# A change to a kernel

A Trainium2 kernel in raw Bass. Each change is traced through the code before it is run; then its result is given, and at the end why.

## The inputs

From the reference program:

~~~python
kernel_name = 'mk_adaln_attn_ffn_d1_seqx_r4_0b67e6'
~~~

The reference program's inputs, by name, type and shape:

~~~text
x: float32 [32, 64, 512]
itok_B_0_7: int32 [32]
fside_8xS_0: float32 [8, 64]
itok_B_0_6: int32 [32]
L0_cond_weights: float32 [8, 64, 64]
L0_attn_in_proj_w: float32 [2048, 512]
L0_attn_conv1d_w: float32 [1024, 4]
L0_attn_x_proj_w: float32 [160, 1024]
L0_attn_dt_proj_w: float32 [1024, 128]
L0_attn_dt_proj_bias: float32 [1024]
L0_attn_A_log: float32 [1024, 16]
L0_attn_D_param: float32 [1024]
L0_attn_out_proj_w: float32 [512, 1024]
L0_cond2_W: float32 [512, 512]
L0_cond2_A: float32 [8, 16, 512]
L0_cond2_Bm: float32 [8, 512, 16]
L0_cond2_scalings: float32 [8]
L0_ffn_gate_w: float32 [16, 512]
L0_ffn_expert_up_w: float32 [16, 704, 512]
L0_ffn_expert_down_w: float32 [16, 512, 352]
L0_ffn_shared_up_w: float32 [1408, 512]
L0_ffn_shared_down_w: float32 [512, 704]
~~~

## The kernel

This version passes the check below. Parts that the changes do not touch are left out, as marked.

~~~python
from contextlib import ExitStack
import numpy as np
import concourse.bass as bass
from concourse import mybir
from concourse.alu_op_type import AluOpType as ALU
F32, I32 = mybir.dt.float32, mybir.dt.int32
ACT = mybir.ActivationFunctionType
AX = mybir.AxisListType
P = 128
LOG_EXP = "natural_log_exp_and_others"
BATCH, SEQ, DM = 32, 64, 512
TOK = BATCH * SEQ
DIN, NST, RANK, TAPS, SUBJ = 1024, 16, 128, 4, 8
BLK = 512
NBLK = TOK // BLK
BB = BLK // SEQ
TB = BLK // P
KM = DM // P
DT = DIN // P
HALVES = 2
HT = DT // HALVES
STEPS = HALVES * NST
SCANS = STEPS * HT
SUMS = STEPS * TB
RING = 2
BESIDE = [
    [["turn1", "cond0"], ["out0", "dt4"], ["out1"], ["ln4", "out2", "cond1"],
# ... lines 28 to 30 left out
    [["turn0", "x7"], ["z2", "silu1"], ["w0", "z3"], ["rank0", "zsilu0"],
# ... lines 32 to 35 left out
LINE = [pieces for half in BESIDE for pieces in half]
ROWS = BATCH + 2 * BB
CONDS = BB // RING
AHEAD = [f"cond{c}" for c in range(CONDS)] + [f"x{e}" for e in range(DT)] + [
    "silu0", "silu1", "rank0", "rank1", "dt0", "ln0", "bc0", "bc1", "dt1", "ln1", "ct", "dt2", "ln2", "dt3", "ln3"]
AFTER = ["turn1"] + [f"out{i}" for i in range(2 * KM)] + ["xa"] + [
# ... lines 42 to 51 left out
BANKS = 2
BODY = [piece for pieces in LINE for piece in pieces]
def runs(j, piece):
    name, i = name_and_number(piece)
    if j == 0 and (piece == "turn1" or name in OF_LAST_BLOCK):
# ... lines 57 to 60 left out
class Use:
    def __init__(self, uses, by_act):
        self.by_act = by_act
        self.bank = len(uses) % BANKS
        self.last = uses[-BANKS] if len(uses) >= BANKS else None
        uses.append(self)
    def filled(self, full, emptied):
        self.number = full
        self.place = emptied
SECTIONS = [("ahead", 0, AHEAD)]
SECTIONS += [("body", j, [piece for piece in BODY if runs(j, piece)]) for j in range(NBLK)]
SECTIONS += [("after", NBLK, AFTER)]
def uses_by_piece():
    uses, of = [], {}
    full, emptied = 0, {True: 0, False: 0}
    for section, j, pieces in SECTIONS:
        for piece in pieces:
# ... lines 78 to 83 left out
            else:
                of[section, j, piece] = [Use(uses, by_act) for _ in range(HT if name == "turn" else 1)]
# ... lines 86 to 95 left out
class Place:
    def __init__(self, section, j, piece):
        ahead = section == "ahead"
        self.block = 0 if ahead else j + 1 if piece in NEXT else j
        self.uses = USES_OF.get((section, j, piece), [])
        if self.uses:
            use = self.uses[0]
            self.bank = use.bank
            self.full = use.number
            if use.by_act:
# ... lines 106 to 118 stand in the diff
        section, of, piece = STREAM[n - SLOTS]
        if section == "body":
            at = of * STEPS + step_of(piece) + 2
            if at == j * STEPS + m:
                due.append(n)
    return due
ARENA = (("u", DT * BLK), ("delta", DT * BLK), ("h", RING * HT * BLK), ("dbx", HT * BLK), ("xc", DT * BLK),
         ("zs", DT * BLK), ("sp", 2 * RING * BLK))
ARENA_WIDTH = sum(width for _, width in ARENA)
def arena_at(name):
    return sum(width for _, width in ARENA[:[known for known, _ in ARENA].index(name)])
def mamba(nc, ctx, arena, ident, logits, parts, x_pad, itok, cond_w, cond_b, rows_d, in_wT, xp_wT, dt_wT, out_wT, chan, ident_d,
          mix_d, bt_d, x1_d, x2_d, x2T_d):
    NCH = NST + TAPS + 2
    A0, W0, DTB, DSK = 0, NST, NST + TAPS, NST + TAPS + 1
    def sb(name, shape, dt=F32):
        return ctx.enter_context(nc.sbuf_tensor(name, shape, dt))
    def ps(name, shape):
        return ctx.enter_context(nc.psum_tensor(name, shape, F32))
    def sem(name):
        return ctx.enter_context(nc.semaphore(name))
    def in_arena(name, width=None):
        at = arena_at(name)
        return arena[:, at:at + (width or dict(ARENA)[name])]
    wt = sb("wt", [P, SLOTS, KM, P])
    w_xp = sb("w_xp", [P, DT, RANK + 2 * NST])
    w_dt = sb("w_dt", [RANK, DIN])
    b_T = sb("b_T", [NADAPT * LRANK, DM])
# ... lines 147 to 150 left out
    a_neg = sb("a_neg", [P, DT, NST])
# ... lines 152 to 154 left out
    hid = sb("hid", [P, RING, KM, BLK])
    xpad = sb("xpad", [P, RING, BB, SEQ + TAPS - 1])
    skip = sb("skip", [P, DT, BLK])
    rank = sb("rank", [RANK, BLK])
    c_next = sb("c_next", [P, TB, NST])
    c_now = sb("c_now", [P, TB, NST])
    b_all = sb("b_all", [P, RING, BLK])
# ... lines 162 to 172 stand in the diff
    delta = in_arena("delta").rearrange("p (d t) -> p d t", d=DT)
    h = in_arena("h").rearrange("p (s d t) -> p s d t", s=RING, d=HT)
    dbx = in_arena("dbx").rearrange("p (d t) -> p d t", d=HT)
    xc = in_arena("xc").rearrange("p (d t) -> p d t", d=DT)
    zs = in_arena("zs").rearrange("p (d t) -> p d t", d=DT)
    sp_e, sp_w = [in_arena("sp")[:, i * RING * BLK:(i + 1) * RING * BLK].rearrange("p (s t) -> p s t", s=RING)
                  for i in range(2)]
    da = [ps(f"da{i}", [P, BLK]) for i in range(RING)]
    hT = [ps(f"hT{t}", [P, HT * P]) for t in range(TB)]
    banks = [ps(f"bank{i}", [P, BLK]) for i in range(BANKS)]
    const_in = sem("const_in")
    mix_in = sem("mix_in")
    wt_full = [sem(f"wt_full{s}") for s in range(SLOTS)]
# ... lines 186 to 193 left out
    x2_stored = [sem(f"x2_stored{s}") for s in range(RING)]
# ... lines 195 to 207 left out
    bank_full = sem("bank_full")
# ... lines 209 to 217 left out
    delta_step = sem("delta_step")
    u_ready = sem("u_ready")
    da_full = sem("da_full")
    dbx_made = sem("dbx_made")
# ... lines 222 to 230 stand in the diff
    row_w = u[0:ROWS].rearrange("p d t -> p (d t)")[:, 0:SEQ * SEQ]
    x_blk = x_pad.rearrange("(k b) c f -> k b c f", b=BB)
    x_rows = x_pad.rearrange("b c f -> (b c) f").rearrange("(k t p) f -> k t p f", t=TB, p=P)
    x1_rows = x1_d.rearrange("(k t p) f -> k t p f", t=TB, p=P)
    x2_rows = x2_d[0:TOK].rearrange("(k t p) f -> k t p f", t=TB, p=P)
    with nc.Block() as block:
        @block.sync
        def _(sp):
            def load_b(j, m):
# ... lines 240 to 242 left out
                row = bt_d[bass.ds(j, 1), m % NST, :]
                sp.dma_start(b_all[:, m % RING, :], row.broadcast_to([P, BLK])).then_inc(b_full[m % RING], 16)
            def load_tile(n):
                section, j, piece = STREAM[n]
                name, i = name_and_number(piece)
                if n >= SLOTS:
                    sp.wait_ge(bank_full, Place(*STREAM[n - SLOTS]).full + 1)
                if name == "x":
                    tile = in_wT[:, :, i * P:(i + 1) * P]
                elif name == "z":
                    tile = in_wT[:, :, DIN + i * P:DIN + (i + 1) * P]
                elif name == "out":
                    tile = out_wT[:, i % 2 * HT:i % 2 * HT + HT, i // 2 * P:(i // 2 + 1) * P]
                elif name == "xa":
# ... lines 257 to 259 left out
                sp.dma_start(wt[:, n % SLOTS], tile).then_inc(wt_full[n % SLOTS], 16)
# ... lines 261 to 266 left out
            def store_x1(section, j, t):
                sp.wait_ge(act_emptied, Place(section, j, f"xr{t}").act + 1)
                sp.dma_start(x1_rows[j, t], res[:, t, :]).then_inc(x1_stored, 16)
            def store_x2T(section, j):
                sp.wait_ge(act_emptied, Place(section, j, f"w{KM - 1}").act + 1)
                sp.dma_start(x2T_d[j - 1], x2T[:]).then_inc(x2T_stored, 16)
            def store_x2(section, j, t):
                sp.wait_ge(act_emptied, Place(section, j, f"row{t}").act + 1)
                sp.dma_start(x2_rows[j - 1, t], x2_sb[:, t % RING, :]).then_inc(x2_stored[t % RING], 16)
# ... lines 276 to 281 left out
            for n in range(SLOTS):
# ... lines 283 to 287 left out
            sp.dma_start(b_T[:], mix_d["b_T"]).then_inc(mix_in, 16)
# ... lines 289 to 291 left out
            for n in range(SLOTS, SLOTS + DT):
                load_tile(n)
            for j in range(NBLK):
                for m in range(STEPS):
# ... lines 296 to 300 left out
                    for t in range(TB if j else 0):
                        if m == step_of(f"xr{t}") + 2:
                            store_x1("body", j, t)
                    if j and m == step_of(f"w{KM - 1}") + 2:
                        store_x2T("body", j)
                    for t in range(TB if j else 0):
                        if m == step_of(f"row{t}") + 2:
                            store_x2("body", j, t)
# ... lines 309 to 312 left out
            for n in range(SLOTS, len(STREAM)):
                if STREAM[n - SLOTS][0] == "after":
# ... lines 315 to 322 left out
            for s in range(RING):
                sp.wait_ge(x2_stored[s], 16 * TB // RING * NBLK)
        @block.tensor
        def _(pe):
            def take(at, i=0):
                use = at.uses[i]
                if use.last is not None:
                    pe.wait_ge(act_emptied if use.last.by_act else dve_emptied, use.last.place + 1)
                return banks[use.bank]
            def cond(at, c):
# ... lines 333 to 338 left out
                mm.then_inc(bank_full, 1)
            def tile_of(section, j, piece):
                n = TILE_OF[section, j, piece]
                pe.wait_ge(wt_full[n % SLOTS], 16 * (n // SLOTS + 1))
                return wt[:, n % SLOTS]
            def in_proj(section, j, at, piece):
                bank = take(at)
                if piece == "x0":
                    pe.wait_ge(act_emptied, Place(section, j, f"cond{CONDS - 1}").act + 1)
# ... lines 348 to 351 left out
                mm.then_inc(bank_full, 1)
            def rank_proj(at, part):
                bank = banks[at.bank]
                pe.wait_ge(xc_ready, at.block * HALVES + part + 1)
# ... lines 356 to 359 left out
                if part == 1:
                    mm.then_inc(bank_full, 1)
            def bc_proj(at, part):
                bank = banks[at.bank]
                if part == 0:
                    take(at)
                for d in range(part * HT, part * HT + HT):
                    mm = nc.tensor.matmul(bank[0:2 * NST, :], w_xp[:, d, RANK:], xc[:, d, :],
                                          start=(d == 0), stop=(d == DT - 1))
                if part == 1:
                    mm.then_inc(bank_full, 1)
            def turn_bc(section, j, at):
                bank = take(at)
                pe.wait_ge(act_emptied, Place(section, j, "bc0").act + 1)
                for t in range(TB):
                    mm = nc.tensor.matmul(bank[:, t * 2 * NST:(t + 1) * 2 * NST], bc[:, t * P:(t + 1) * P],
                                          ident[0:2 * NST, 0:2 * NST], start=True, stop=True)
                mm.then_inc(bank_full, 1)
            def dt_proj(section, j, at, d):
                bank = take(at)
                if d == 0:
                    pe.wait_ge(act_emptied, Place(section, j, "rank0").act + 1)
# ... lines 382 to 388 stand in the diff
                        mm = nc.tensor.transpose(bank[:, t * P:(t + 1) * P], yacc[:, t, d * P:(d + 1) * P], ident[:])
                    mm.then_inc(bank_full, 1)
            def out_proj(section, j, at, i):
                f, part = divmod(i, 2)
                bank = banks[at.bank]
# ... lines 394 to 401 left out
                if part == 1:
# ... lines 403 to 406 left out
                    mm.then_inc(bank_full, 1)
            def x1_row(section, j, at, t):
                bank = take(at)
                pe.wait_ge(act_emptied, Place(section, j, f"out{2 * KM - 1}").act + 1)
                for k in range(KM):
                    mm = nc.tensor.transpose(bank[:, k * P:(k + 1) * P], x1T[:, k, t * P:(t + 1) * P], ident[:])
                mm.then_inc(bank_full, 1)
            def adapters(section, j, at):
                bank = take(at)
                pe.wait_ge(act_emptied, Place(section, j, f"out{2 * KM - 1}").act + 1)
# ... lines 417 to 419 left out
                mm.then_inc(bank_full, 1)
            def mixed(section, j, at, e):
                bank = take(at)
                w = tile_of(section, j, f"w{e}")
# ... lines 424 to 430 stand in the diff
                for k in range(KM):
                    mm = nc.tensor.transpose(bank[:, k * P:(k + 1) * P], x2T[:, k, t * P:(t + 1) * P], ident[:])
                mm.then_inc(bank_full, 1)
            def gate_logits(section, j, at):
                bank = take(at)
                pe.wait_ge(act_emptied, Place(section, j, f"w{KM - 1}").act + 1)
# ... lines 437 to 440 left out
                mm.then_inc(bank_full, 1)
            def piece_of(section, j, piece):
                at = Place(section, j, piece)
# ... lines 444 to 446 left out
                elif name in ("x", "z"):
                    in_proj(section, j, at, piece)
                elif name == "rank":
                    rank_proj(at, i)
                elif name == "bc":
                    bc_proj(at, i)
                elif name == "ct":
                    turn_bc(section, j, at)
                elif name == "dt":
                    dt_proj(section, j, at, i)
                elif name == "turn":
                    turn(at, i)
                elif name == "out":
                    out_proj(section, j, at, i)
                elif name == "xr":
                    x1_row(section, j, at, i)
                elif name == "xa":
                    adapters(section, j, at)
                elif name == "w":
                    mixed(section, j, at, i)
                elif name == "row":
                    x2_row(section, j, at, i)
                elif name == "lg":
# ... lines 470 to 477 stand in the diff
                    mm.then_inc(hT_full, 1)
            pe.wait_ge(const_in, 32)
            pe.wait_ge(ones_set, 1)
            for piece in AHEAD:
# ... lines 482 to 485 left out
            for j in range(NBLK):
                for m in range(STEPS):
                    mine = [piece for piece in at_step(j, m) if name_and_number(piece)[0] in EMPTIED]
                    for piece in mine[:1]:
                        piece_of("body", j, piece)
                    turn_h(j, m, range(0, TB // 2))
                    for piece in mine[1:]:
                        piece_of("body", j, piece)
# ... lines 494 to 497 left out
        def _(act):
            def load_x(block, c):
                x_rows = x_blk[bass.ds(block + 1, 1), c * RING:(c + 1) * RING].rearrange("o s c f -> c (o s) f")
                act.dma_start(x_in[0:SEQ, :, :], x_rows).then_inc(x_full, 16)
                w_rows = rows_d[bass.ds(block * BB + c * RING, RING)].rearrange("s (c l) -> c s l", l=SEQ)
                act.dma_start(w_sel[:], w_rows).then_inc(x_full, 16)
            def cond(at, c):
                act.wait_ge(bank_full, at.full + 1)
                rows = slice(c * RING * SEQ, (c + 1) * RING * SEQ)
                nc.scalar.copy(hid[:, at.block % RING, :, rows].rearrange("p k (s l) -> p s k l", s=RING),
                               banks[at.bank][:].rearrange("p (s k l) -> p s k l", s=RING, k=KM)).then_inc(act_emptied, 1)
                if c + 1 < CONDS:
                    load_x(at.block, c + 1)
                elif at.block + 1 < NBLK:
                    load_x(at.block + 1, 0)
            def conv_in(section, at, e):
                act.wait_ge(bank_full, at.full + 1)
# ... lines 515 to 521 left out
                rows = banks[at.bank][:].rearrange("p (b l) -> p b l", b=BB)
                nc.scalar.copy(xpad[:, e % RING, :, TAPS - 1:], rows)
                nc.scalar.mul(xc[:, e, :], banks[at.bank][:], ch[:, e, W0 + TAPS - 1:W0 + TAPS]).then_inc(act_emptied, 1)
            def silu_x(at, half):
                mine = slice(half * HT, half * HT + HT)
                act.wait_ge(conv_step, (at.block * DT + half * HT + HT) * (TAPS - 1))
                nc.scalar.activation(xc[:, mine, :], xc[:, mine, :], ACT.Silu).then_inc(xc_ready, 1)
                nc.scalar.preload_act_table_set(LOG_EXP)
            def silu_z(j, half):
                mine = slice(half * HT, half * HT + HT)
                act.wait_ge(act_emptied, Place("body", j, f"z{half * HT + HT - 1}").act + 1)
                nc.scalar.activation(zs[:, mine, :], zs[:, mine, :], ACT.Silu).then_inc(zs_ready, 1)
                nc.scalar.preload_act_table_set(LOG_EXP)
            def skips(j, at, i):
                for e in (2 * i, 2 * i + 1):
                    if i == 0:
                        if j:
                            act.wait_ge(bank_full, Place("body", j, "out7").full + 1)
                        act.wait_ge(xc_ready, (at.block + 1) * HALVES)
                    nc.scalar.mul(skip[:, e, :], xc[:, e, :], ch[:, e, DSK:DSK + 1]).then_inc(skip_ready, 1)
            def rank_out(at):
                act.wait_ge(bank_full, at.full + 1)
                nc.scalar.copy(rank[:], banks[at.bank][:]).then_inc(act_emptied, 1)
            def bc_out(at):
                act.wait_ge(bank_full, at.full + 1)
                act.wait_ge(x1_stored, max(at.block - 1, 0) * 16 * TB)
                nc.scalar.copy(bc, banks[at.bank][0:2 * NST, :]).then_inc(act_emptied, 1)
                act.wait_ge(act_emptied, at.act + 1)
                act.dma_start(bt_d[bass.ds(at.block, 1)].rearrange("o n t -> (o n) t"), bc[0:NST, :]).then_inc(bt_stored, 16)
            def softplus(section, at, d):
                bias = ch[:, d, DTB:DTB + 1]
                s = d % RING
                act.wait_ge(bank_full, at.full + 1)
                if section == "body" or d >= RING:
                    act.wait_ge(corr_ready, at.block * DT + d - RING + 1)
                if section == "body":
                    act.wait_ge(da_full, at.block * SCANS - (SCANS // HALVES if d < HT else 0) + 1)
                nc.scalar.activation(sp_e[:, s, :], banks[at.bank][:], ACT.Abs, bias=bias).then_inc(sp_step, 1)
                nc.scalar.activation(delta[:, d, :], banks[at.bank][:], ACT.Relu, bias=bias).then_inc(act_emptied, 1)
                act.wait_ge(sp_step, at.block * (2 * DT) + 2 * d + 1)
                nc.scalar.activation(sp_e[:, s, :], sp_e[:, s, :], ACT.Exp, scale=-1.0).then_inc(sp_step, 1)
            def log1p(section, at, d):
                s = d % RING
                act.wait_ge(sp_step, at.block * (2 * DT) + 2 * d + 2)
                if section == "body" or d >= RING:
                    act.wait_ge(delta_step, at.block * (2 * DT) + 2 * (d - RING) + 1)
                if section == "body":
                    act.wait_ge(dbx_made, at.block * SCANS + DBX0 - (SCANS // HALVES if d < HT else 0))
                nc.scalar.activation(sp_w[:, s, :], sp_e[:, s, :], ACT.Identity, bias=1.0)
                nc.scalar.activation(u[:, d, :], sp_e[:, s, :], ACT.Ln, bias=1.0).then_inc(sp_ready, 1)
            def z_out(at, e):
                act.wait_ge(bank_full, at.full + 1)
# ... lines 574 to 578 left out
                nc.scalar.copy(zs[:, e, :], banks[at.bank][:]).then_inc(act_emptied, 1)
            def x1_out(at, f):
                act.wait_ge(bank_full, at.full + 1)
                nc.scalar.copy(x1T[:, f, :], banks[at.bank][:]).then_inc(act_emptied, 1)
            def x1_row_out(at, t):
                act.wait_ge(bank_full, at.full + 1)
                nc.scalar.copy(res[:, t, :], banks[at.bank][:]).then_inc(act_emptied, 1)
            def mixed_out(at, e):
                act.wait_ge(bank_full, at.full + 1)
                act.wait_ge(x2T_stored, 16 * (at.block - 1))
                nc.scalar.copy(x2T[:, e, :], banks[at.bank][:]).then_inc(act_emptied, 1)
            def x2_row_out(at, t):
                act.wait_ge(bank_full, at.full + 1)
                act.wait_ge(x2_stored[t % RING], 16 * (TB // RING * (at.block - 1) + t // RING))
                nc.scalar.copy(x2_sb[:, t % RING, :], banks[at.bank][:]).then_inc(act_emptied, 1)
            def logits_out(at):
                act.wait_ge(bank_full, at.full + 1)
                nc.scalar.copy(logits[:, at.block - 1].rearrange("p t e -> p (t e)"), banks[at.bank][:, 0:TB * EXP]) \
                    .then_inc(act_emptied, 1)
            def piece_of(section, j, piece):
                at = Place(section, j, piece)
# ... lines 600 to 602 left out
                elif name == "x":
                    conv_in(section, at, i)
                elif name == "silu":
                    silu_x(at, i)
                elif name == "zsilu":
                    silu_z(j, i)
                elif name == "skip":
                    skips(j, at, i)
                elif name == "rank" and i == 1:
                    rank_out(at)
                elif name == "bc" and i == 1:
                    bc_out(at)
                elif name == "dt":
                    softplus(section, at, i)
                elif name == "ln":
                    log1p(section, at, i)
                elif name == "z":
                    z_out(at, i)
                elif name == "out" and i % 2:
                    x1_out(at, i // 2)
                elif name == "xr":
                    x1_row_out(at, i)
                elif name == "w":
                    mixed_out(at, i)
                elif name == "row":
                    x2_row_out(at, i)
                elif name == "lg":
                    logits_out(at)
            def decay(j, g, n, i):
                m = g * NST + n
                d = g * HT + i
                if n == 0:
                    act.wait_ge(delta_step, j * (2 * DT) + 2 * d + 2)
                act.wait_ge(scan_done, j * SCANS + HT * m + i + 1 + SCAN0 - RING)
                rows = delta[:, d, :].rearrange("p (b l) -> p b l", b=BB)
# ... lines 638 to 643 stand in the diff
            nc.scalar.activation(a_neg[:], ch[:, :, A0:A0 + NST], ACT.Exp).then_inc(a_step, 1)
            act.wait_ge(a_step, 1)
            nc.scalar.mul(a_neg[:], a_neg[:], -1.0).then_inc(a_step, 1)
            act.wait_ge(rows_stored, 32)
            load_x(0, 0)
            act.wait_ge(set_up, N_SET)
            act.wait_ge(a_step, 2)
            for piece in AHEAD:
                piece_of("ahead", 0, piece)
            for j in range(NBLK):
# ... lines 654 to 659 stand in the diff
                                piece_of("body", j, piece)
            for piece in AFTER:
                if name_and_number(piece)[0] not in EMPTIED_BY_DVE:
                    piece_of("after", NBLK, piece)
            act.wait_ge(act_emptied, Place("after", NBLK, "lg").act + 1)
# ... lines 665 to 667 left out
        def _(dve):
            def conv(at, e):
                dve.wait_ge(act_emptied, at.act + 1)
                out = xc[:, e, :].rearrange("p (b l) -> p b l", b=BB)
                for k in range(TAPS - 1):
                    if k:
                        dve.wait_ge(conv_step, at.block * ((TAPS - 1) * DT) + (TAPS - 1) * e + k)
                    nc.vector.scalar_tensor_tensor(out=out, in0=xpad[:, e % RING, :, k:k + SEQ],
                                                   scalar=ch[:, e, W0 + k:W0 + k + 1], in1=out,
                                                   op0=ALU.mult, op1=ALU.add).then_inc(conv_step, 1)
            def correct(at, d):
                s = d % RING
                dve.wait_ge(sp_ready, at.block * DT + d + 1)
                nc.vector.scalar_tensor_tensor(out=sp_w[:, s, :], in0=sp_w[:, s, :], scalar=-1.0, in1=sp_e[:, s, :],
                                               op0=ALU.add, op1=ALU.subtract, reverse1=True).then_inc(corr_ready, 1)
            def c_out(section, at):
                dve.wait_ge(bank_full, at.full + 1)
                if section == "body":
                    dve.wait_ge(c_copied, at.block)
                both = banks[at.bank][:, 0:TB * 2 * NST].rearrange("p (t n) -> p t n", t=TB)
                nc.vector.tensor_copy(c_next[:], both[:, :, NST:]).then_inc(dve_emptied, 1)
            def make_u(at, d):
                dve.wait_ge(delta_step, at.block * (2 * DT) + 2 * d + 2)
                dve.wait_ge(xc_ready, at.block * HALVES + d // HT + 1)
                nc.vector.tensor_tensor(u[:, d, :], delta[:, d, :], xc[:, d, :], ALU.mult).then_inc(u_ready, 1)
            def add_skip(at, half, i):
                d = half * HT + i
                dve.wait_ge(skip_ready, at.block * DT + (0 if half else d + 1) + SKIP0)
                dve.wait_ge(bank_full, at.full + i + 1)
                nc.vector.tensor_tensor(skip[:, d, :], banks[at.uses[i].bank][:], skip[:, d, :], ALU.add).then_inc(dve_emptied, 1)
                if half:
                    dve.wait_ge(zs_ready, at.block * HALVES)
                    dve.wait_ge(dve_emptied, at.dve + i + 1)
                    nc.vector.tensor_tensor(skip[:, d, :], skip[:, d, :], zs[:, d, :], ALU.mult).then_inc(y_ready[1], 1)
# ... lines 702 to 709 stand in the diff
                dve.wait_ge(mix_in, 16 * MIX_CONSTS)
                nc.vector.tensor_copy(ids_f, ids_i).then_inc(mask_step, 1)
                dve.wait_ge(mask_step, 1)
                nc.vector.tensor_scalar(mask[:], ids_f, row_scale[:, 0:1], row_scale[:, 1:2], ALU.is_equal, ALU.mult) \
# ... lines 714 to 723 left out
            def piece_of(section, j, piece):
                at = Place(section, j, piece)
# ... lines 726 to 728 left out
                elif name == "ln":
                    correct(at, i)
                elif name == "ct":
                    c_out(section, at)
                elif name == "xa":
                    masked(at)
# ... lines 735 to 757 stand in the diff
            nc.vector.memset(x_in[SEQ:SEQ + 1, :, :], 1.0).then_inc(ones_set, 1)
            dve.wait_ge(set_up, N_SET)
            for piece in AHEAD:
                piece_of("ahead", 0, piece)
                if piece.startswith("ln"):
                    make_u(Place("ahead", 0, piece), name_and_number(piece)[1])
# ... lines 764 to 770 stand in the diff
                    for i in range(HT):
                        scan(j, g, n, i)
                        if n == 0:
                            turned = f"turn{1 - g}"
                            if not runs(j, turned):
                                continue
                            if i == RING - 1:
                                add_skip(Place("body", j, turned), 1 - g, 0)
                            if i >= RING:
                                add_skip(Place("body", j, turned), 1 - g, i - 1)
                        elif i % RING == RING - 1:
                            for t in range(i - RING + 1, i + 1):
                                add_state(j, g, n - 1, t)
                    if n == 0 and runs(j, turned):
                        add_skip(Place("body", j, turned), 1 - g, HT - 1)
                    for piece in at_step(j, m):
                        if name_and_number(piece)[0] in ("ct", "xa"):
                            piece_of("body", j, piece)
                    if m:
                        for piece in at_step(j, m - 1):
                            if name_and_number(piece)[0] in ("x", "ln"):
                                piece_of("body", j, piece)
                    if m >= 2:
                        for piece in at_step(j, m - 2):
                            if piece.startswith("ln"):
                                make_u(Place("body", j, piece), name_and_number(piece)[1])
                    if n == NST - 1:
                        for t in range(TB):
                            add_state(j, g, n, t)
                for piece in at_step(j, STEPS - 2):
                    if piece.startswith("ln"):
                        make_u(Place("body", j, piece), name_and_number(piece)[1])
            for i in range(HT):
                add_skip(Place("after", NBLK, "turn1"), 1, i)
# ... lines 805 to 808 left out
        def _(pool):
            def finish_delta(at, d):
                pool.wait_ge(corr_ready, at.block * DT + d + 1)
                nc.gpsimd.tensor_tensor(u[:, d, :], u[:, d, :], sp_w[:, d % RING, :], ALU.add).then_inc(delta_step, 1)
                pool.wait_ge(delta_step, at.block * (2 * DT) + 2 * d + 1)
                nc.gpsimd.tensor_tensor(delta[:, d, :], delta[:, d, :], u[:, d, :], ALU.add).then_inc(delta_step, 1)
            def gate(j, d):
                at = Place("body", j, "turn0")
                pool.wait_ge(zs_ready, at.block * HALVES + 1)
                pool.wait_ge(dve_emptied, at.dve + d + 1)
                nc.gpsimd.tensor_tensor(skip[:, d, :], skip[:, d, :], zs[:, d, :], ALU.mult).then_inc(y_ready[0], 1)
            def piece_of(section, j, piece):
                name, i = name_and_number(piece)
                if name == "ln":
                    finish_delta(Place(section, j, piece), i)
                elif name == "gate":
                    gate(j, i)
            def inflow(j, g, n, i):
                m = g * NST + n
                d = g * HT + i
                if n == 0:
                    pool.wait_ge(u_ready, j * DT + d + 1)
                if i == 0:
                    pool.wait_ge(b_full[m % RING], j * (16 * STEPS // RING) + 16 * (m // RING + 1))
# ... lines 833 to 838 stand in the diff
                                             in_offset=bass.IndirectOffsetOnAxis(ap=itok_sb[:, 0:1], axis=0)) \
                    .then_inc(row_w_full, 16)
            pool.sem_inc(dbx_made, DBX0)
            pool.sem_inc(y_ready[0], Y0)
            pool.wait_ge(set_up, N_SET)
            for piece in AHEAD:
                piece_of("ahead", 0, piece)
            for j in range(NBLK):
# ... lines 847 to 852 stand in the diff
                            due = due + [piece for later in range(m - behind + 1, STEPS) for piece in at_step(j, later)]
                        for piece in due:
                            if piece.startswith(name):
                                piece_of("body", j, piece)
            raw = [hid[:, s].rearrange("p k t -> p (k t)")[:, 0:2 * SPAD] for s in range(RING)]
            def load_raw(i):
                nc.gpsimd.dma_start(raw[i % RING], parts["raw"][i]).then_inc(ahead_full[i % RING], 16)
            pool.wait_ge(bank_full, Place("body", NBLK - 1, f"z{DT - 1}").full + 1)
            load_raw(0)
            pool.wait_ge(hT_full, NBLK * SUMS)
# ... lines 863 to 875 left out
NADAPT, LRANK = 8, 16
EXP, GROUPS, TOP_GROUPS, TOP = 16, 4, 2, 4
# ... lines 878 to 883 left out
TILES = TOK // P
# ... lines 885 to 901 left out
def product(nc, out, lhs, rhs, first, last):
# ... lines 903 to 905 left out
    return nc.tensor.matmul(out, lhs_lo, rhs_hi, start=False, stop=last)
# ... lines 907 to 911 left out
def rank(nc, dve, keep):
# ... lines 913 to 927 left out
    yield follows(nc.vector.tensor_reduce(total[:], sc[:], AX.X, ALU.add))
# ... lines 929 to 933 left out
    own = g_top[:].unsqueeze(3).broadcast_to([P, TILES, GROUPS, GROUPS])
    dve.wait_ge(keep["tri_in"], 32)
    yield follows(nc.vector.tensor_tensor(g_more[:], other, own, ALU.is_gt))
    yield follows(nc.vector.tensor_tensor(g_tie[:], other, own, ALU.is_equal))
    yield follows(nc.vector.tensor_tensor(g_tie[:], g_tie[:], tri_g[:].unsqueeze(1).broadcast_to([P, TILES, GROUPS, GROUPS]), ALU.mult))
    yield follows(nc.vector.tensor_tensor(g_more[:], g_more[:], g_tie[:], ALU.add))
    yield follows(nc.vector.tensor_reduce(g_rank[:], g_more[:], AX.X, ALU.add))
    yield follows(nc.vector.tensor_scalar(g_rank[:], g_rank[:], float(TOP_GROUPS), None, ALU.is_lt))
    yield follows(nc.vector.tensor_tensor(by_group, by_group, g_rank[:].unsqueeze(3).broadcast_to([P, TILES, GROUPS, PER_GROUP]), ALU.mult))
    for j in range(NBLK):
        mine = sc[:, j * TB:(j + 1) * TB, :]
        other = mine.unsqueeze(2).broadcast_to([P, TB, EXP, EXP])
        own = mine.unsqueeze(3).broadcast_to([P, TB, EXP, EXP])
        yield follows(nc.vector.tensor_tensor(e_more[:], other, own, ALU.is_gt))
        yield follows(nc.vector.tensor_tensor(e_tie[:], other, own, ALU.is_equal))
# ... lines 949 to 965 left out
def shared(nc, keep, x1_d, x2_d, x2T_d, d, up_d, dn_d, out_d):
    ctx = ExitStack()
    def sb(name, shape, dt=F32):
        return ctx.enter_context(nc.sbuf_tensor(name, shape, dt))
    def ps(name, shape):
        return ctx.enter_context(nc.psum_tensor(name, shape, F32))
    def sem(name):
        return ctx.enter_context(nc.semaphore(name))
# ... lines 974 to 993 left out
    before = sb("before", [P, EXP, TILES])
# ... lines 995 to 1053 left out
    with ctx, nc.Block() as block:
# ... lines 1055 to 1146 left out
        def _(dve):
# ... lines 1148 to 1152 left out
            def expert(j, last=False):
# ... lines 1154 to 1173 left out
                for t in range(TB):
# ... lines 1175 to 1177 left out
                    nc.vector.tensor_tensor(res[:, t, :], yp[t % RING][:], res[:, t, :], ALU.add).then_inc(y_out, 1)
# ... lines 1179 to 1233 left out
            def list_out():
                dve.wait_ge(picks_summed, CHUNKS)
                lists = keep["lists"]
                nc.vector.tensor_scalar(lists[:, :, 0], list_ps[:, 0:LIST_TILES], pad_row_f[:, 0:1], None, ALU.add).then_inc(listed, 1)
# ... lines 1238 to 1275 left out
        def _(pool):
# ... lines 1277 to 1280 left out
            for s in range(RING):
                pool.sem_inc(gathers, 1)
# ... lines 1283 to 1286 left out
def experts(nc, keep, up_d, dn_d, x2_d, out_d):
    ctx = ExitStack()
    def sb(name, shape, dt=F32):
        return ctx.enter_context(nc.sbuf_tensor(name, shape, dt))
    def ps(name, shape):
        return ctx.enter_context(nc.psum_tensor(name, shape, F32))
    def sem(name):
        return ctx.enter_context(nc.semaphore(name))
# ... lines 1295 to 1320 left out
    added = sem("added")
# ... lines 1322 to 1361 left out
    with ctx, nc.Block() as block:
        @block.sync
        def _(sp):
# ... lines 1365 to 1380 left out
            for r in range(RING):
                sp.sem_inc(slots_full[r], 16)
            for r in range(RING, TILES_AHEAD):
                load_slots(r, r)
            sp.sem_inc(w_full[0], 32)
            for r in range(1, WSEMS):
                load_weights(r, r)
            def tile(j, r):
                i = j * TURN + r
                sp.wait_ge(added, 16 * (i + 2))
# ... lines 1391 to 1393 left out
            def last_steps(count):
                sp.wait_ge(added, 16 * (count + LAG + 1))
# ... lines 1396 to 1402 left out
        def _(pe):
# ... lines 1404 to 1442 left out
            pe.sem_inc(y_full, 1)
# ... lines 1444 to 1462 left out
        def _(act):
# ... lines 1464 to 1480 left out
            act.sem_inc(y_out, Y0)
            act.sem_inc(silu_done, 1)
# ... lines 1483 to 1490 left out
            def tile(j, r):
# ... lines 1492 to 1499 left out
                act.wait_ge(added, 16 * (i + 1))
                nc.scalar.mul(y[:, r % YS, :], yp[r % RING][:], slots[:, r, 1:2].bitcast(F32)).then_inc(y_out, 1)
            run_tiles(act, tile)
        @block.vector
        def _(dve):
# ... lines 1505 to 1534 left out
            dve.sem_inc(a_done, 1)
            dve.sem_inc(aT_out, 1)
            dve.sem_inc(gate_ready, 1)
            dve.sem_inc(up_ready, 1)
            dve.sem_inc(dn_ready, 1)
# ... lines 1540 to 1569 left out
        def _(pool):
            def gather(s, r, loaded, turned):
# ... lines 1572 to 1574 left out
                pool.sem_inc(gathers, 1)
# ... lines 1576 to 1578 left out
            def add_rows(r):
                nc.gpsimd.indirect_dma_start(out=out_d, out_offset=bass.IndirectOffsetOnAxis(ap=slots[:, r % LISTS, 0:1], axis=0),
                                             in_=y[:, r % YS, :], in_offset=None, compute_op=ALU.add).then_inc(added, 16)
            def add(i, r):
                pool.wait_ge(y_out, i + Y0 - LAG + 1)
                pool.wait_ge(added, i * 16 + 16)
                pool.sem_inc(scatters, 1)
# ... lines 1586 to 1704 left out
~~~

## The check

Each version is built for the chip and then run in the instruction-level simulator with its race detector on. The run must end, and the outputs must be finite and agree with the reference within bounds. A version can fail by a data race, a semaphore race, a deadlock, NaN or inf, wrong values, a read of memory that it has not written, or a refusal by the build. The simulator fills memory that was never written with NaN and refuses most reads of bytes that still belong to an earlier tile. The race detector takes semaphore waits and drains, with what follows from them, as order. Queue order serves between TensorE's matmuls and transposes, except in the row-tile case below; on another engine it does not order a compute instruction's write after an earlier compute instruction's read, whatever the distance. It also counts as data races, when nothing orders them, two engines on one PSUM bank and 32-partition quadrant, reads included; two matmuls from different row tiles of one tiling mode into one bank and quadrant; and two Pool instructions in which different Q7 cores both read or both write the same 16 partitions, the cores being counted from each operand's start partition. A wait on an engine's compute instruction covers its earlier compute instructions. Most reads of SBUF or PSUM bytes last written under another tensor's name are refused, padding included.

## Change 1, to the kernel above

~~~diff
--- before.py
+++ after.py
@@ -106,13 +106,24 @@
                 self.act = use.place
             else:
                 self.dve = use.place
+SHIFTED = (2, 3)
+SHIFTED_STATES = NST - 2
+def shifted(m, t):
+    return t in SHIFTED and m % NST < SHIFTED_STATES
+def sums_by_dve(j, m, t):
+    own = [(k, tile) for k in range(STEPS) for tile in range(TB) if not shifted(k, tile)]
+    return j * len(own) + sum(at <= (m, t) for at in own)
+def scaled_by_act(j, m):
+    return j * HALVES * SHIFTED_STATES + m // NST * SHIFTED_STATES + min(m % NST + 1, SHIFTED_STATES)
+def added_states(j, m):
+    return scaled_by_act(j, m) - (j * HALVES + m // NST + 1)
 def turned_bc(block):
     return Place("ahead", 0, "ct") if block == 0 else Place("body", block - 1, "ct")
 STREAMED = {"x", "z", "out", "xa", "w"}
 STREAM = [(section, j, piece) for section, j, pieces in SECTIONS for piece in pieces
           if name_and_number(piece)[0] in STREAMED]
 TILE_OF = {use: n for n, use in enumerate(STREAM)}
-SLOTS = 6
+SLOTS = 5
 def tiles_due(j, m):
     due = []
     for n in range(SLOTS, len(STREAM)):
@@ -162,11 +173,12 @@
     yacc = sb("yacc", [P, TB, HT * P])
     res = sb("res", [P, TB, DM])
     x1T = sb("x1T", [P, KM, BLK])
-    xam = sb("xam", [NADAPT * LRANK, BLK])
     x2T = sb("x2T", [P, KM, BLK])
     x2_sb = sb("x2_sb", [P, RING, DM])
     bc = res[0:2 * NST, 0, :]
     row_b = x1T[0:ROWS, 0, 0:SEQ]
+    xam = x2_sb[:, 1, :]
+    stage = sb("stage", [P, len(SHIFTED), HT * P])
     ids_i = x2_sb[:, 0, 0:BATCH].bitcast(I32)
     ids_f = x2_sb[:, 0, BATCH:2 * BATCH]
     u = in_arena("u").rearrange("p (d t) -> p d t", d=DT)
@@ -222,9 +234,12 @@
     scan_done = sem("scan_done")
     hT_full = sem("hT_full")
     sum_done = sem("sum_done")
+    scaled = {t: sem(f"scaled{t}") for t in SHIFTED}
+    added = {t: sem(f"state_added{t}") for t in SHIFTED}
     c_copied = sem("c_copied")
     y_ready = [sem(f"y_ready{half}") for half in range(HALVES)]
-    DBX0, SCAN0, SUM0 = RING * HT, HT, TB
+    DBX0, SCAN0 = RING * HT, HT
+    ADDED = 16
     SKIP0, Y0 = 1, HT
     MIX_CONSTS = 4
     N_SET = 3
@@ -382,7 +397,7 @@
                 nc.tensor.matmul(bank[:], w_dt[:, d * P:(d + 1) * P], rank[:], start=True, stop=True) \
                     .then_inc(bank_full, 1)
             def turn(at, half):
-                pe.wait_ge(sum_done, at.block * SUMS + SUM0 + (0 if half else SUMS // HALVES))
+                pe.wait_ge(sum_done, sums_by_dve(at.block - 1, STEPS - 1, TB - 1) if half else sums_by_dve(at.block, NST - 1, TB - 1))
                 for d in range(HT):
                     bank = take(at, d)
                     for t in range(TB):
@@ -424,7 +439,7 @@
                 for k in range(KM):
                     nc.tensor.matmul(bank[:], w[:, k, :], x1T[:, k, :], start=(k == 0), stop=False)
                 pe.wait_ge(dve_emptied, Place(section, j, "xa").dve + 1)
-                nc.tensor.matmul(bank[:], b_T[:, e * P:(e + 1) * P], xam[:], start=False, stop=True).then_inc(bank_full, 1)
+                nc.tensor.matmul(bank[:], b_T[:, e * P:(e + 1) * P], xam, start=False, stop=True).then_inc(bank_full, 1)
             def x2_row(section, j, at, t):
                 bank = take(at)
                 pe.wait_ge(act_emptied, Place(section, j, f"w{KM - 1}").act + 1)
@@ -470,8 +485,12 @@
                     gate_logits(section, j, at)
             def turn_h(j, m, tiles):
                 pe.wait_ge(scan_done, j * SCANS + SCAN0 + HT * (m + 1))
+                last = (j, m - 1) if m else (j - 1, STEPS - 1)
                 for t in tiles:
-                    pe.wait_ge(sum_done, j * SUMS + TB * m + t + 1)
+                    if last[0] >= 0 and shifted(last[1], t):
+                        pe.wait_ge(scaled[t], scaled_by_act(*last))
+                    elif last[0] >= 0:
+                        pe.wait_ge(sum_done, sums_by_dve(*last, t))
                     for d in range(HT):
                         mm = nc.tensor.transpose(hT[t][:, d * P:(d + 1) * P], h[:, m % RING, d, t * P:(t + 1) * P],
                                                  ident[:])
@@ -638,6 +657,18 @@
                 out = da[i % RING][:].rearrange("p (b l) -> p b l", b=BB)
                 nc.scalar.activation(out[:, :, 1:], rows[:, :, 1:], ACT.Exp, scale=a_neg[:, d, n:n + 1]) \
                     .then_inc(da_full, 1)
+            def scale_state(j, m, t):
+                n = m % NST
+                act.wait_ge(hT_full, j * SUMS + TB * m + t + 1)
+                if n == 0:
+                    act.wait_ge(c_copied, j + 1)
+                    if m or j:
+                        act.wait_ge(bank_full, Place("body", j, "turn0" if m else "turn1").uses[-1].number + 1)
+                    out = yacc[:, t, :]
+                else:
+                    act.wait_ge(added[t], ADDED * (added_states(j, m) - 1))
+                    out = stage[:, SHIFTED.index(t), :]
+                nc.scalar.mul(out, hT[t][:], c_now[:, t, n:n + 1]).then_inc(scaled[t], 1)
             act.sem_inc(skip_ready, SKIP0)
             nc.scalar.preload_act_table_set(LOG_EXP)
             act.wait_ge(const_in, 32)
@@ -654,6 +685,9 @@
                 for m in range(STEPS):
                     for i in range(HT):
                         decay(j, *divmod(m, NST), i)
+                        for t in SHIFTED:
+                            if m >= 2 and shifted(m - 2, t) and i == t - SHIFTED[0] + 1:
+                                scale_state(j, m - 2, t)
                         if m and i % RING == RING - 1:
                             mine = [piece for piece in at_step(j, m - 1) if name_and_number(piece)[0] not in EMPTIED_BY_DVE | {"gate"}]
                             for piece in (mine[:1] if i == RING - 1 else mine[1:]):
@@ -702,8 +736,9 @@
             def masked(at):
                 b = at.block - 1
                 dve.wait_ge(mask_step, 2)
+                dve.wait_ge(x2_stored[1], 16 * TB // RING * b)
                 dve.wait_ge(bank_full, at.full + 1)
-                nc.vector.tensor_tensor(xam[:].rearrange("p (b l) -> p b l", b=BB), banks[at.bank][:].rearrange("p (b l) -> p b l", b=BB),
+                nc.vector.tensor_tensor(xam.rearrange("p (b l) -> p b l", b=BB), banks[at.bank][:].rearrange("p (b l) -> p b l", b=BB),
                                         mask[:, b * BB:(b + 1) * BB].unsqueeze(2).broadcast_to([P, BB, SEQ]),
                                         ALU.mult).then_inc(dve_emptied, 1)
             def make_mask():
@@ -735,23 +770,29 @@
             def scan(j, g, n, i):
                 m = g * NST + n
                 at = j * SCANS + HT * m + i
+                if i == 0 and j * SUMS + TB * (m - 1) > 0:
+                    dve.wait_ge(hT_full, j * SUMS + TB * (m - 1))
                 dve.wait_ge(da_full, at + 1)
                 dve.wait_ge(dbx_made, at + DBX0 + 1)
                 nc.vector.tensor_tensor_scan(h[:, n % RING, i, :], da[i % RING][:], dbx[:, i, :], 0.0,
                                              ALU.mult, ALU.add).then_inc(scan_done, 1)
             def add_state(j, g, n, t):
-                at = j * SUMS + TB * (g * NST + n) + t
+                m = g * NST + n
+                if shifted(m, t):
+                    return
                 scalar = c_now[:, t, n:n + 1]
-                dve.wait_ge(hT_full, at + 1)
+                dve.wait_ge(hT_full, j * SUMS + TB * m + t + 1)
                 if n == 0:
                     dve.wait_ge(c_copied, j + 1)
                     nc.vector.tensor_scalar(yacc[:, t, :], hT[t][:], scalar, None, ALU.mult).then_inc(sum_done, 1)
                 else:
-                    dve.wait_ge(sum_done, at + SUM0 - TB + 1)
+                    if shifted(m - 1, t):
+                        dve.wait_ge(added[t], ADDED * added_states(j, m - 1))
+                    else:
+                        dve.wait_ge(sum_done, sums_by_dve(j, m - 1, t))
                     nc.vector.scalar_tensor_tensor(out=yacc[:, t, :], in0=hT[t][:], scalar=scalar, in1=yacc[:, t, :],
                                                    op0=ALU.mult, op1=ALU.add).then_inc(sum_done, 1)
             dve.sem_inc(scan_done, SCAN0)
-            dve.sem_inc(sum_done, SUM0)
             for s in range(RING):
                 nc.vector.memset(da[s][:].rearrange("p (b l) -> p b l", b=BB)[:, :, 0:1], 0.0).then_inc(set_up, 1)
             nc.vector.memset(xpad[:, :, :, 0:TAPS - 1], 0.0).then_inc(set_up, 1)
@@ -764,7 +805,10 @@
             make_mask()
             for j in range(NBLK):
                 dve.wait_ge(dve_emptied, turned_bc(j).dve + 1)
-                dve.wait_ge(sum_done, j * SUMS + SUM0)
+                if j:
+                    dve.wait_ge(sum_done, sums_by_dve(j - 1, STEPS - 1, TB - 1))
+                    for t in SHIFTED:
+                        dve.wait_ge(scaled[t], scaled_by_act(j - 1, STEPS - 1))
                 nc.vector.tensor_copy(c_now[:], c_next[:]).then_inc(c_copied, 1)
                 for m in range(STEPS):
                     g, n = divmod(m, NST)
@@ -833,6 +877,10 @@
                 pool.wait_ge(scan_done, j * SCANS + HT * m + i + 1)
                 nc.gpsimd.tensor_tensor(dbx[:, i, :], u[:, d, :], b_all[:, m % RING, :], ALU.mult) \
                     .then_inc(dbx_made, 1)
+            def add_shifted(j, m, t):
+                pool.wait_ge(scaled[t], scaled_by_act(j, m))
+                nc.gpsimd.dma_start(out=yacc[:, t, :], in_=stage[:, SHIFTED.index(t), :], accum_op=ALU.add) \
+                    .then_inc(added[t], ADDED)
             pool.wait_ge(itok_in, 16)
             for table, rows in ((cond_w, row_w), (cond_b, row_b)):
                 nc.gpsimd.indirect_dma_start(out=rows, out_offset=None, in_=table,
@@ -847,6 +895,9 @@
                 for m in range(STEPS):
                     for i in range(HT):
                         inflow(j, *divmod(m, NST), i)
+                    for t in SHIFTED:
+                        if m >= 2 and (m - 2) % NST and shifted(m - 2, t):
+                            add_shifted(j, m - 2, t)
                     for behind, name in ((1, "gate"), (2, "ln")):
                         due = at_step(j, m - behind) if m >= behind else []
                         if m == STEPS - 1:
~~~

### Trace

1. Hunks in order.
 - Helpers: `SHIFTED=(2,3)`, `SHIFTED_STATES=14`, `sums_by_dve`, `scaled_by_act`, `added_states`; `SLOTS` 6 to 5.
 - `xam` becomes `x2_sb[:, 1, :]`; new `stage` [128, 2, 512] fp32.
 - New semaphores `scaled[2,3]`, `added[2,3]`; `SUM0` goes.
 - PE: waits in `turn` and `turn_h`; `xam` operand.
 - ACT: `scale_state` reads `hT[2]`, `hT[3]`, writes `yacc` or `stage`.
 - DVE: new wait in `masked`, in `scan` (`hT_full`), in `add_state`, before the `c_now` copy.
 - Pool: `add_shifted`, an accumulating DMA from `stage` to `yacc`.

2. Counts. `own` has 28 states with 2 tiles and 4 states with 4: 56+16 = 72 per block. `scaled_by_act(j,m)` gives 1 at (0,0), 14 at (0,13), 14 at (0,15), 15 at (0,16), 28 at (0,31), 29 at (1,0). `added_states` is 26j+13g+n: 0 at (0,0), 1 at (0,1), 13 at (0,13), 13 at (0,16), 14 at (0,17), 26 at (0,29). ACT issues at step m the state m-2, so m=31 issues state 29, the last shifted one of the block; nothing is left over. Pool skips n=0 by `(m - 2) % NST` and issues 13 adds per half. The counts agree.

3. DVE's `sum_done` order. At step m it does state m-1, t=0,1 after i=1 and t=2,3 after i=3; at n=15 also state m, all t. That is rising (m,t), as `sums_by_dve` counts. `turn` half 0 waits up to (block,15,3), half 1 for 72*block. Both end in state 15, which DVE still does on all four tiles. The counter starts at 0 now, and the printed waits have no `SUM0` left.

4. Is `yacc[:, 2]` ordered? n=0: ACT writes it after `bank_full` of the last `turn` use, so PE has read the old sums; for m=16 that is `turn0`, for m=0 and j>0 `turn1`, and for j=0 none is needed. n=1: ACT writes `stage`, Pool waits `scaled[t] >= 2`, which covers the n=0 write too, then the DMA adds. n=2: ACT first waits `added[t] >= 16*(2-1)`, so the n=1 DMA has fully landed; Pool's wait on `scaled` 3 then orders DMA 2 after DMA 1. The Trainium skill's DMA page warns that an accumulate holds nothing between its read and write, and that when two DMAs in flight share one semaphore, a wait for the first one's count can pass before it has fully landed; here only one per tile is ever in flight. Closed.

5. Is `stage` overwritten early at a half's start? State 17: wait `16*(14-1)` = 208 = all adds of half 0. State 1 of block 1: `added_states` = 27, wait 16*26. Closed.

6. PSUM `hT[t]`. PE writes state m in t=2,3 after `scaled` for state m-1 if that was shifted, otherwise after `sum_done`. State 14 waits `scaled` 14, state 15 and state 16 wait for DVE's counts. ACT and DVE both wait `hT_full` for their own state, so they never read one bank together. The four `hT` tensors are 2 KiB each, one bank each. Closed.

7. `h` ring. DVE used to learn from its own sums that the transposes were finished; now it would not for every tile. The added wait is `hT_full >= j*SUMS + TB*(m-1)`. At m=2: 4, i.e. state 0, the one in slot 0. At m=17: 64, states 0..15, covering state 15. At j=1, m=0: 124, through state 30. For m=0,1 of block 0 nothing has been read. Closed.

8. `c_now`. ACT waits `c_copied >= j+1` at n=0 and its later instructions follow that. DVE rewrites `c_now` after its own 72*j sums and after `scaled[t] >= 28*j`. The copy is ordered after every ACT read.

9. Deadlock around the four engines. At step m, DVE's scan 0 needs `hT_full` for state m-2. PE's t=3 there needs `scaled` of m-3, from ACT at step m-1, i=2. That needs decay (m-1,2), so scan (m-1,0), earlier on DVE; and `added` of state m-4, from Pool at step m-2 after its inflows, which need scans of m-3. All point backwards. At step 15, DVE's sum of state 14 needs `added` of 13; Pool issues it at step 15 after inflow (15,3), which needs scan (14,3); ACT's scale of 13 sits behind decay (15,2), which needs scan (15,0), already issued. No cycle.

10. Side pieces in that ring. Pool now does `finish_delta` for step s after `add_shifted(s)`, which needs ACT step s+2, i=2. ACT's `log1p(d)` waits for `delta_step` of d-2. A cycle would need `ln(d)` to be in the same step as `ln(d-2)`, or to be ACT's first piece of the very next step after it. There are 8 `ln` pieces per block, four of them in AHEAD order, and `ln4` shares step 3 with nothing like it; the remaining schedule lines are left out. ACT pieces that need `conv_step` or `corr_ready` need DVE work one step back, which DVE finishes before it reaches the new `hT_full` wait. DVE's `make_u` of step m-2 waits on Pool's step m, behind ACT's i=2, which depends on no later DVE work. At step 31, Pool issues add 29 before the trailing `ln` work, so DVE's sum of state 30 is served. No printed line closes a cycle.

11. `xam` in `x2_sb` slot 1. Writer DVE waits `x2_stored[1] >= 32*b`: for body j=1, b=0; for j=2, 32, both odd-tile stores of block 0; in the after section 96. PE reads it in `w0..w3`. ACT's `row1` overwrites it after `bank_full` for `row1`, which PE issues after the `w` pieces (`x2_row` waits `w3` emptied, and matmuls complete in program order as the Trainium skill's TensorE page states). `ids_i`, `ids_f` lie in slot 0. The shape is [128,512], the same as before, and the tensor name is shared by all accessors. Closed.

12. `SLOTS=5`. Initial loads 0..4, then n=5..12 wait for the ahead uses 0..7 (`x0..x7`). Body loads are issued at step_of(n-5)+2. A block has 29 tiles in 32 steps; at the printed density of two per step, tile n is used at least 2 steps after tile n-5, and SP's tile loads and its stores at step m wait for pieces of about two steps back. In the after section, 13 tiles: the last load waits on `out7`. `wt_full[n % 5]` has one load in flight per slot. The full step list is left out.

13. Space and legality. SBUF: stage +4096 bytes, `xam` -2048, one `wt` slot -2048: net 0. Semaphores: +4, -1. ACT reads PSUM fp32, writes SBUF with a [P,1] fp32 scale. The accumulating DMA is issued from GpSimd, SBUF to SBUF, fp32 both sides, no PSUM; the Trainium skill ties accumulation to SWDGE, which this is. All of `yacc[:, t, :]` is written by the n=0 product before any add reads it.

14. Weighing. No fault is met in the printed lines. The riskiest new access is the DMA accumulate into `yacc`; it is closed by `act.wait_ge(added[t], ADDED * (added_states(j, m) - 1))` with Pool's wait on `scaled`, and at the handover by DVE's wait on `added`. What remains is a cycle through schedule lines not printed, either Pool's delayed `ln` work or the five weight slots. The forecast is a pass.

Verdict before the run: it passes the check (chance of passing: 80 in 100).

### Result

The version passed the check. It also gave the right result on a Trainium2 chip.

## Why change 1 passed

A near version failed with a data race:

~~~text
RaceCondition: Single-core race (core 0)
WRITE(arena_kept) without proper synchronization with prior op READ(arena_kept) which is PE instruction #105, but this WRITE is only synchronized with PE instructions through #104.
Prior Instruction I-810 :  PE Matmult wait:S[scan_done]>=8 out=[dt.float32@hT2_set:[[512, 128], [1, 128]]] in=[dt.float32@ident_kept_set:[[128, 128], [1, 128]], dt.float32@arena_kept_set+8448:[[24576, 128], [1, 128]]] start_tensor_calc=True stop_tensor_calc=True is_transpose=True tile_size=(128, 128) tile_position=(0, 0) 
[cut]
~~~

From that version to this one:

~~~diff
--- before.py
+++ after.py
@@ -771,4 +771,6 @@
                 m = g * NST + n
                 at = j * SCANS + HT * m + i
+                if i == 0 and j * SUMS + TB * (m - 1) > 0:
+                    dve.wait_ge(hT_full, j * SUMS + TB * (m - 1))
                 dve.wait_ge(da_full, at + 1)
                 dve.wait_ge(dbx_made, at + DBX0 + 1)
~~~

The easiest place to break was the two-slot `h` ring. The scan of state m overwrites slot `n % RING`, which holds state m-2, so PE's sixteen transposes of state m-2 (four for each of four tiles) must be finished first.

Before the change, DVE summed all four tiles. It waited on `hT_full` for each, including t=3 of state m-2, before scan (m, 0). Now `shifted(m, t)` makes `add_state` return early for tiles 2 and 3, and those waits go with it. ACT's decays cannot stand in: decays (2,0) and (2,1) precede `scale_state` for state 0, tile 2.

The added `hT_full >= j*SUMS + TB*(m-1)` restores the order. At m=2 it asks for 4, all of state 0.

The near version lacks only those two lines. Its message names the PE read: `hT2`, `scan_done>=8` (SCAN0 4 + 4, so state 0), arena offset 8448 = 8192 + 256, which is slot 0, d=0, tile 2. The writer is not named; likely it is scan (2, 0). "Only through #104" fits DVE's last wait, on tile 1.

The deciding rule comes from the check and the message: a write needs a semaphore path from the earlier read on another engine. The Trainium skill agrees that engines synchronise only through semaphores.

The trace in hindsight. The forecast was right. Step 7 decided it: it names the lost waits and tests the new one at 4, 64 and 124, all correct. One false detail, not bearing on the result. Step 7, "For m=0,1 of block 0 nothing has been read": at m=1 PE may already be reading state 0 in slot 0; what is unread is slot 1, which that scan writes. Steps 10 and 12 rested on left-out schedule lines; the pass settles their doubts about a cycle through Pool's `ln` work or five weight slots for the check, and the correct chip run shows no hang there.

To carry over. When some of an engine's reads are moved to another engine, list the semaphore waits that leave with them, and check whether a later write by the first engine relied on those waits to be ordered after a third engine's reads of a reused slot.
